# A change to a kernel

A Trainium2 kernel in raw Bass. Each change is traced through the code before it is run; then its result is given, and at the end why.

## The inputs

The reference program's inputs, by name, type and shape:

~~~text
x: float32 [8, 256, 128]
ctx_768: float32 [8, 256, 96]
L0_xattn_Wq: float32 [128, 128]
L0_xattn_Wk: float32 [128, 96]
L0_xattn_Wv: float32 [128, 96]
L0_xattn_Wo: float32 [128, 128]
L0_ffn_gate_w: float32 [128, 8]
L0_ffn_gate_b: float32 [8]
L0_ffn_sw1: float32 [1, 128, 256]
L0_ffn_sb1: float32 [1, 256]
L0_ffn_sw2: float32 [1, 128, 128]
L0_ffn_sb2: float32 [1, 128]
L0_ffn_rw1: float32 [8, 128, 256]
L0_ffn_rb1: float32 [8, 256]
L0_ffn_rw2: float32 [8, 128, 128]
L0_ffn_rb2: float32 [8, 128]
~~~

## The kernel

This version passes the check below. Parts that the changes do not touch are left out, as marked.

~~~python
from contextlib import ExitStack
import concourse.bass as bass
from concourse import mybir
F32 = mybir.dt.float32
F32R = mybir.dt.float32r
ALU = mybir.AluOpType
ACT = mybir.ActivationFunctionType
X = mybir.AxisListType.X
P = 128
EPS = 1e-5
def xattn_moe_kernel(nc, x, ctx, wq, wk, wv, wo, gate_w, gate_b, sw1, sb1, sw2, sb2, rw1, rb1, rw2, rb2, out):
    B, S, D = x.shape
    DC = ctx.shape[2]
    E = rw1.shape[0]
    NX = E + 1
    FF = rw2.shape[1]
    IB = S // P
    CB = 2
    TC = CB * IB
    N = TC * P
    C = B // CB
    assert D == P and FF == P and N == 512 and NX % 3 == 0
    with ExitStack() as stack:
        def sb(name, shape, dt=F32):
            return stack.enter_context(nc.sbuf_tensor(name, shape, dt))
        def sem(name):
            return stack.enter_context(nc.semaphore(name))
        bank = [stack.enter_context(nc.psum_tensor(f"bank{i}", [P, 512], F32)) for i in range(8)]
        x_sb = sb("x_sb", [P, B * IB, D])
        ctx_sb = sb("ctx_sb", [P, B * IB, DC])
        wq_sb, wk_sb, wv_sb, wo_sb = sb("wq_sb", [P, D]), sb("wk_sb", [P, DC]), sb("wv_sb", [P, DC]), sb("wo_sb", [P, D])
# ... lines 32 to 38 stand in the diff
        ident = sb("ident", [P, P])
        mean_of_partitions = sb("mean_of_partitions", [P, P])
# ... lines 41 to 55 stand in the diff
        ln_veps = sb("ln_veps", [P, 2, TC])
        ln_rstd = sb("ln_rstd", [P, TC])
        row_powers = sb("row_powers", [P, 2, 2, TC])
        xn = sb("xn", [P, TC, D])
        x_t = sb("x_t", [P, 2, N])
        ctx_t = sb("ctx_t", [DC, 2, N])
        u_sb = sb("u_sb", [P, 2, N])
        v_sb = sb("v_sb", [P, C, TC, D])
# ... lines 64 to 75 left out
        row_sum = sb("row_sum", [P, CB, IB])
        row_inv = sb("row_inv", [P, CB, IB])
        prob_t = sb("prob_t", [P, CB, IB, S])
        x1 = sb("x1", [P, B * IB, D])
        logits_part = sb("logits_part", [P, TC, E])
        logits = sb("logits", [P, TC, E])
        g_sum, g_inv = sb("g_sum", [P, TC]), sb("g_inv", [P, TC])
        g_z, g_exp, g_p = sb("g_z", [P, TC, E]), sb("g_exp", [P, TC, E]), sb("g_p", [P, TC, E])
        g_best = [sb(f"g_best{k}", [P, TC]) for k in range(2)]
        g_first = [sb(f"g_first{k}", [P, TC]) for k in range(2)]
        g_eq = [sb(f"g_eq{k}", [P, TC, E]) for k in range(2)]
        g_rank = [sb(f"g_rank{k}", [P, TC, E]) for k in range(2)]
        g_hot = [sb(f"g_hot{k}", [P, TC, E]) for k in range(2)]
        g_left, g_mask, g_cw = sb("g_left", [P, TC, E]), sb("g_mask", [P, TC, E]), sb("g_cw", [P, TC, E])
# ... lines 90 to 103 stand in the diff
        dve_order = sem("dve_order")
        ln_var, ln_r, xn_ready = [sem("ln1_var"), sem("ln2_var")], [sem("ln1_r"), sem("ln2_r")], sem("xn_ready")
        xt_ps, xt_sb, ctxt_ps, ctxt_sb = sem("xt_ps"), sem("xt_sb"), sem("ctxt_ps"), sem("ctxt_sb")
        u_ps, u_ready, v_ps, v_ready = sem("u_ps"), sem("u_ready"), sem("v_ps"), sem("v_ready")
        qk_ps, qk_ready = sem("qk_ps"), sem("qk_ready")
        sim_ps, simstat_sb, simavg_ps, simavg_sb = sem("sim_ps"), sem("simstat_sb"), sem("simavg_ps"), sem("simavg_sb")
        simvar_sb, simr_sb, negmax_sb = sem("simvar_sb"), sem("simr_sb"), sem("negmax_sb")
        prob_sb, probt_ps, probt_sb, attn_ps, x1_ready = sem("prob_sb"), sem("probt_ps"), sem("probt_sb"), sem("attn_ps"), sem("x1_ready")
        x2t_ps, x2_head_sb, x2_rest_sb = sem("x2t_ps"), sem("x2_head_sb"), sem("x2_rest_sb")
        lg_ps, lg_sb = sem("lg_ps"), sem("lg_sb")
        mask_sb, pick_ready = sem("mask_sb"), sem("pick_ready")
        gz_sb, gexp_sb, cw_sb, cwt_ps, cwt_sb = sem("gz_sb"), sem("gexp_sb"), sem("cw_sb"), sem("cwt_ps"), sem("cwt_sb")
        a_ps, b_ps, cw_ps, silu_sb, scaled_sb = sem("a_ps"), sem("b_ps"), sem("cw_ps"), sem("silu_sb"), sem("scaled_sb")
        act_sb, y_ps = sem("act_sb"), sem("y_ps")
        out_ps, outt_sb, tok_ps, final_sb = sem("out_ps"), sem("outt_sb"), sem("tok_ps"), sem("final_sb")
        x_dram = x.rearrange("b (p i) d -> p b i d", i=IB)
        ctx_dram = ctx.rearrange("b (p i) d -> p b i d", i=IB)
        out_dram = out.rearrange("(c b) (p i) d -> c p b (i d)", i=IB, b=CB)
        def tiles(c):
            return slice(TC * c, TC * (c + 1))
        def per_token(v, shape):
            return v.unsqueeze(2).broadcast_to(shape)
        HID, CW_B, OUT_B, PROB, LATE = bank[0:3], bank[3], bank[4], bank[5:7], bank[7]
        TOKENS = [CW_B, LATE]
        def early(c):
# ... lines 129 to 153 stand in the diff
            return parts(NX * (c + 1) - 1)
        block = stack.enter_context(nc.Block())
        @block.sync
        def _(sp):
            def load_x(c):
                sp.dma_start(x_sb[:, tiles(c), :].rearrange("p (b i) d -> p b i d", i=IB),
                             x_dram[:, CB * c:CB * (c + 1)]).then_inc(x_in[c], 16)
            def load_ctx(c):
                sp.dma_start(ctx_sb[:, tiles(c), :].rearrange("p (b i) d -> p b i d", i=IB),
                             ctx_dram[:, CB * c:CB * (c + 1)]).then_inc(ctx_in[c], 16)
            load_ctx(0)
# ... lines 165 to 182 stand in the diff
            for c in range(C):
                if len(out_parts(c)) == 1:
                    sp.wait_ge(final_sb, c + 1)
                    sp.dma_start(out_dram[c], x1[:, tiles(c), :].rearrange("p (b i) d -> p b (i d)", i=IB)).then_inc(stored, 16)
                else:
                    for h in range(CB):
                        t = TC * c + IB * h
                        sp.wait_ge(final_sb, c + 1 + h)
                        sp.dma_start(out_dram[c, :, h], x1[:, t:t + IB, :].rearrange("p i d -> p (i d)")).then_inc(stored, 16)
            sp.wait_ge(stored, 16 * (C + 1))
        @block.gpsimd
        def _(pool):
            order = [0]
            def wait_own(ins):
# ... lines 197 to 213 stand in the diff
                    pool.wait_ge(prob_sb, CB * c)
                pool.tensor_tensor(sim_r[:, :], sim_veps[:, :], minus_half[:, 0:CB], ALU.pow).then_inc(simr_sb, 1)
            def split_rests(lo, hi):
                for k, (head, rest, whole) in enumerate(split_list()):
                    if lo <= k < hi:
                        pool.wait_ge(w_heads, k + 1)
                        pool.tensor_tensor(rest, whole, head.bitcast(F32), ALU.subtract).then_inc(w_rests, 1)
            wait_own(pool.memset(minus_half[:, :], -0.5))
# ... lines 222 to 252 stand in the diff
        def _(scalar):
            copy = scalar.copy
            def x_copy(c):
                scalar.wait_ge(xt_ps, c + 1)
                if c >= 2:
                    scalar.wait_ge(sim_ps, CB * (c - 1))
                copy(x_t[:, c % 2, :], early(c)[0][:, :]).then_inc(xt_sb, 1)
            def ctx_copy(c):
                scalar.wait_ge(ctxt_ps, c + 1)
                if c >= 2:
# ... lines 263 to 272 stand in the diff
            def exponentials(c):
# ... lines 274 to 280 stand in the diff
                                                 bias=neg_max[:, IB * j + i:IB * j + i + 1],
                                                 scale=row_scale[:, IB * j + i:IB * j + i + 1],
                                                 accum_out=row_sum[:, j, i:i + 1])
                    last.then_inc(prob_sb, 1)
            def prob_copy(m):
# ... lines 286 to 296 stand in the diff
                    scalar.wait_ge(cw_sb, c)
# ... lines 298 to 306 stand in the diff
                        copy(head, whole).then_inc(w_heads, 1)
            def expert_silu(c, e):
                n, k = NX * c + e, e % 3
# ... lines 310 to 312 left out
                for _, cols in parts(n):
                    scalar.activation(silu[:, k, cols], HID[(2 * n) % 3][:, cols], ACT.Silu, bias=b1_cols[:, 0, e:e + 1]).then_inc(silu_sb, 1)
            def out_bias(c):
                scalar.wait_ge(y_ps, NX * (c + 1) + len(out_parts(c)) - 1)
                if c >= 1:
                    scalar.wait_ge(tok_ps, c)
                for _, cols in out_parts(c):
                    scalar.activation(out_t[:, cols], OUT_B[:, cols], ACT.Identity, bias=sb2_col[:, :]).then_inc(outt_sb, 1)
            for dst, src in ((wk_sb, wk), (wq_sb, wq)):
                scalar.dma_start(dst[:, :], src).then_inc(qk_in, 16)
            for dst, src in ((wo_sb, wo), (wv_sb, wv)):
                scalar.dma_start(dst[:, :], src).then_inc(vo_in, 16)
            ctx_copy(0)
            x_copy(0)
# ... lines 327 to 356 stand in the diff
                x_copy(c)
            def projection_copies(c):
                u_copy(c)
                v_copy(c)
            def prob_copies(c):
                for j in range(CB):
                    prob_copy(CB * c + j)
            pieces = {"input_copies": input_copies, "projection_copies": projection_copies, "exponentials": exponentials,
# ... lines 365 to 379 left out
        def _(dve):
            order = [0]
            def own(ins):
                order[0] += 1
                return ins.then_inc(dve_order, 1)
            def wait_own():
                dve.wait_ge(dve_order, order[0])
            def center_qk():
                dve.wait_ge(qk_ps, 1)
# ... lines 389 to 409 stand in the diff
            def scores_statistics(m):
                j = m % CB
                scores = early(m // CB)[j]
                dve.wait_ge(sim_ps, m + 1)
                if m >= CB:
                    dve.wait_ge(negmax_sb, m // CB)
                for i in range(IB):
                    own(dve.bn_stats(sim_stats[:, IB * j + i].rearrange("p h k -> p (h k)"), scores[:, i * S:(i + 1) * S]))
# ... lines 418 to 421 left out
            def scores_moments(c):
# ... lines 423 to 426 left out
                dve.wait_ge(ln_r[0], c + 1)
# ... lines 428 to 430 left out
                dve.tensor_tensor(sim_mom[:, 1], sim_ex2[:, :, :],
                                  row_powers[:, c % 2, 1, :].unsqueeze(2).broadcast_to([P, TC, 2]), ALU.mult).then_inc(simstat_sb, 1)
            def scores_variance(c):
                dve.wait_ge(simavg_ps, c + 1)
                dve.tensor_reduce(sim_avg[:, :, :].rearrange("p k j -> p (k j)"),
                                  average(c)[:, 0:4 * TC].rearrange("p (g r) -> p g r", r=2 * IB), X, ALU.add).then_inc(simavg_sb, 1)
                dve.wait_ge(simavg_sb, c + 1)
                own(dve.tensor_tensor(sim_avg_sq[:, :], sim_avg[:, 0, :], sim_avg[:, 0, :], ALU.mult))
                wait_own()
                dve.scalar_tensor_tensor(sim_veps[:, :], sim_avg[:, 1, :], EPS, sim_avg_sq[:, :],
                                         ALU.add, ALU.subtract).then_inc(simvar_sb, 1)
            def scores_scale(c):
                dve.wait_ge(simr_sb, c + 1)
                if c >= 1:
                    dve.wait_ge(prob_sb, CB * c)
                own(dve.tensor_tensor(row_scale[:, :].rearrange("p (j i) -> p j i", i=IB),
                                      row_powers[:, c % 2, 0, :].rearrange("p (j i) -> p j i", i=IB),
# ... lines 448 to 474 stand in the diff
                dve.tensor_tensor(logits[:, :, :], sums[:, :, 1, :], logits_part[:, :, :], ALU.add).then_inc(lg_sb, 1)
                dve.wait_ge(lg_sb, c + 1)
                own(dve.tensor_reduce(g_best[0][:, :], logits[:, :, :], X, ALU.max))
# ... lines 478 to 480 left out
                dve.tensor_tensor(g_z[:, :, :], logits[:, :, :], per_token(g_best[0][:, :], full), ALU.subtract).then_inc(gz_sb, 1)
            def router_select(c):
                for k, left in enumerate((logits, g_left)):
# ... lines 484 to 497 left out
                dve.tensor_tensor(g_mask[:, :, :], g_hot[0][:, :, :], g_hot[1][:, :, :], ALU.add).then_inc(mask_sb, 1)
            def router_weights(c):
# ... lines 500 to 511 left out
                dve.tensor_tensor(cw_parts[:, :, 1, :], g_cw[:, :, :], cw_parts[:, :, 0, :], ALU.subtract).then_inc(cw_sb, 1)
            def expert_gate(c, e, between):
                n, k = NX * c + e, e % 3
                for h, cols in parts(n):
                    dve.wait_ge(silu_sb, n + 1 + h)
                    if e >= 1:
                        dve.wait_ge(cw_ps, E * c + e)
                        dve.tensor_tensor(silu[:, k, cols], silu[:, k, cols], CW_B[:, cols], ALU.mult).then_inc(scaled_sb, 1)
                    if h == 0:
                        between()
                    if e >= 1:
                        dve.wait_ge(scaled_sb, E * c + e + h)
# ... lines 524 to 526 left out
                    dve.scalar_tensor_tensor(act[:, k, cols], HID[(2 * n + 1) % 3][:, cols], b1_cols[:, 1, e:e + 1], silu[:, k, cols],
                                             ALU.add, ALU.mult).then_inc(act_sb, 1)
            def final(c):
                rows = x1[:, tiles(c), :].rearrange("p t d -> p (t d)")
                for h, cols in out_parts(c):
                    dve.wait_ge(tok_ps, c + 1 + h)
# ... lines 533 to 541 stand in the diff
                scores_statistics(CB * c + 1)
                scores_moments(c)
                scores_maxima(CB * c)
                scores_maxima(CB * c + 1)
# ... lines 546 to 555 stand in the diff
            router_logits(0)
# ... lines 557 to 564 stand in the diff
            def statistics_1(c):
                scores_statistics(CB * c + 1)
                scores_moments(c)
# ... lines 568 to 574 stand in the diff
                    pieces[piece](c)
            for n in range(NX * C):
                c, e = n // NX, n % NX
# ... lines 578 to 584 left out
        def _(pe):
            def mm(dst, lhs, rhs, start=True, stop=True):
                return pe.matmul(dst, lhs, rhs, start=start, stop=stop, skip_group_check=True)
            def transpose_x(c):
                pe.wait_ge(x_in[c], 16)
                if c >= 2:
                    pe.wait_ge(probt_sb, CB * c - 1)
                for i in range(TC):
                    last = pe.transpose(early(c)[0][:, i * P:(i + 1) * P], x_sb[:, TC * c + i, :], ident[:, :])
                last.then_inc(xt_ps, 1)
            def transpose_ctx(c):
                pe.wait_ge(ctx_in[c], 16)
                if c >= 2:
                    pe.wait_ge(probt_sb, CB * c)
                for i in range(TC):
                    last = pe.transpose(early(c)[1][0:DC, i * P:(i + 1) * P], ctx_sb[:, TC * c + i, :], ident[:, :])
# ... lines 601 to 607 stand in the diff
                    pe.wait_ge(xt_sb, c + 1)
                for i in range(TC):
# ... lines 610 to 620 stand in the diff
                    last.then_inc(sim_ps, 1)
            def scores_average(c):
                pe.wait_ge(simstat_sb, c + 1)
                if c == 0:
                    pe.wait_ge(consts_ready, 1)
                elif c == 1:
                    pe.wait_ge(v_ready, 2)
                else:
# ... lines 629 to 636 stand in the diff
                                                prob[:, j, i, k * P:(k + 1) * P], ident[:, :])
# ... lines 638 to 661 stand in the diff
                    for k, xs in enumerate((x2_head, x2_rest)):
                        last = mm(LATE[:, i * 2 * E:(i + 1) * 2 * E], xs[:, c, i * P:(i + 1) * P],
                                  gate_parts[:, :, :].rearrange("p h e -> p (h e)"), start=k == 0, stop=k == 1)
                last.then_inc(lg_ps, 1)
# ... lines 666 to 675 stand in the diff
                dst = HID[(2 * n + half) % 3]
                cols = slice(half * FF, (half + 1) * FF)
                if half == 0 and n >= 2:
                    pe.wait_ge(act_sb, n - 1)
                if half == 1 and n >= 1:
                    pe.wait_ge(silu_sb, n)
                mm(dst[:, :], w1_head[:, e, cols], x2_head[:, c, :], True, False)
# ... lines 683 to 691 stand in the diff
                    if c == 0:
                        pe.wait_ge(pick_ready, 1)
                if e == 3 and c >= 1:
                    pe.wait_ge(final_sb, c)
                mm(CW_B[:, :], pick[:, e - 1, :], cw_t[:, c, :]).then_inc(cw_ps, 1)
            def down(n):
                c, e, k = n // NX, n % NX, n % 3
                if e == 0 and c >= 1:
# ... lines 700 to 708 stand in the diff
            def to_tokens(c, cw_used):
                pe.wait_ge(scaled_sb, cw_used)
                for h, cols in out_parts(c):
                    pe.wait_ge(outt_sb, c + 1 + h)
                    for i in range(cols.start // P, cols.stop // P):
                        last = pe.transpose(TOKENS[h][:, i * P:(i + 1) * P], out_t[:, i * P:(i + 1) * P], ident[:, :])
                    last.then_inc(tok_ps, 1)
            pe.wait_ge(ident_ready, 1)
            transpose_ctx(0)
            pe.wait_ge(qk_in, 32)
            mm(bank[1][0:DC, 0:D], wk_sb[:, :], wq_sb[:, :]).then_inc(qk_ps, 1)
            transpose_x(0)
            pe.wait_ge(qk_ready, 1)
# ... lines 722 to 739 stand in the diff
            transpose_prob(0)
            attend(0)
# ... lines 742 to 749 stand in the diff
            def project(c):
                project_u(c)
                project_v(c)
            pieces = {"transpose_inputs": transpose_inputs, "project": project, "scores": scores,
                      "scores_average": scores_average, "transpose_prob": transpose_prob, "attend": attend,
                      "transpose_x2": transpose_x2, "router": router, "transpose_cw": transpose_cw}
            def run(n, place):
                for piece, c in due(PE_AT, n, place):
                    pieces[piece](c)
            for n in range(NX * C):
                c, e = n // NX, n % NX
                if c == 0:
                    pe.wait_ge(w_rests, splits_for(e))
                run(n, 0)
                hidden(c, e, 0)
                if e == 3 and c >= 1:
# ... lines 766 to 771 stand in the diff
                run(n, 3)
                if n >= 2:
                    down(n - 2)
# ... lines 775 to 777 left out
            down(NX * C - 2)
            down(NX * C - 1)
# ... lines 780 to 801 left out
~~~

## The check

Each version is built for the chip and then run in the instruction-level simulator with its race detector on. The run must end, and the outputs must be finite and agree with the reference within bounds. A version can fail by a data race, a semaphore race, a deadlock, NaN or inf, wrong values, a read of memory that it has not written, or a refusal by the build. The simulator fills memory that was never written with NaN and refuses most reads of bytes that still belong to an earlier tile. The race detector takes semaphore waits and drains, with what follows from them, as order. Queue order serves between TensorE's matmuls and transposes, except in the row-tile case below; on another engine it does not order a compute instruction's write after an earlier compute instruction's read, whatever the distance. It also counts as data races, when nothing orders them, two engines on one PSUM bank and 32-partition quadrant, reads included; two matmuls from different row tiles of one tiling mode into one bank and quadrant; and two Pool instructions in which different Q7 cores both read or both write the same 16 partitions, the cores being counted from each operand's start partition. A wait on an engine's compute instruction covers its earlier compute instructions. Most reads of SBUF or PSUM bytes last written under another tensor's name are refused, padding included.

## Change 1, to the kernel above

~~~diff
--- before.py
+++ after.py
@@ -32,7 +32,7 @@
         w1_sb = sb("w1_sb", [P, NX, 2 * FF])
         w2_sb = sb("w2_sb", [P, NX, D])
         b1_rows = sb("b1_rows", [NX, 2 * FF])
-        b2_rows = sb("b2_rows", [P, D])
+        b2_rows = sb("b2_rows", [2 * E, D])
         sb2_col = sb("sb2_col", [P, 1])
         gate_w_sb = sb("gate_w_sb", [P, E])
         gate_b_sb = sb("gate_b_sb", [P, E])
@@ -41,15 +41,14 @@
         minus_half = sb("minus_half", [P, 8])
         powers = sb("powers", [P, 2, TC])
         descending = sb("descending", [P, E])
-        pick_f = sb("pick_f", [P, E, P])
-        pick = sb("pick", [P, E, P], F32R)
+        pick = sb("pick", [2 * E, E, P], F32R)
         wo_t = sb("wo_t", [P, D])
         qk_sum = sb("qk_sum", [DC, 1])
         qk_t = sb("qk_t", [DC, D])
         vo_w = sb("vo_w", [DC, D])
         b1_cols = sb("b1_cols", [P, 2, NX])
         w1_head, w1_rest = sb("w1_head", [P, NX, 2 * FF], F32R), sb("w1_rest", [P, NX, 2 * FF], F32R)
-        b2_head, b2_rest = sb("b2_head", [P, D], F32R), sb("b2_rest", [P, D], F32R)
+        b2_head, b2_rest = sb("b2_head", [2 * E, D], F32R), sb("b2_rest", [2 * E, D], F32R)
         gate_parts = sb("gate_parts", [P, 2, E], F32R)
         ln_stats = sb("ln_stats", [P, 2, TC, 6])
         ln_mv = sb("ln_mv", [P, 2, TC, 2])
@@ -90,14 +89,15 @@
         cw_parts = sb("cw_parts", [P, TC, 2, E])
         x2_head = sb("x2_head", [P, C, N], F32R)
         x2_rest = sb("x2_rest", [P, C, N], F32R)
-        cw_t = sb("cw_t", [P, C, N], F32R)
+        cw_t = sb("cw_t", [2 * E, C, N], F32R)
         silu = sb("silu", [P, 3, N])
         act = sb("act", [P, 3, N])
         out_t = sb("out_t", [P, N])
         x_in = [sem(f"x_in{c}") for c in range(C)]
         ctx_in = [sem(f"ctx_in{c}") for c in range(C)]
         qk_in, vo_in = sem("qk_in"), sem("vo_in")
-        ffn_w_in, small_in, stored = sem("ffn_w_in"), sem("small_in"), sem("stored")
+        gate_in, sw1_in, rw1_in, w2_in, b2_in = sem("gate_in"), sem("sw1_in"), sem("rw1_in"), sem("w2_in"), sem("b2_in")
+        small_in, stored = sem("small_in"), sem("stored")
         ident_ready, consts_ready, pool_order = sem("ident_ready"), sem("consts_ready"), sem("pool_order")
         w_heads, w_rests = sem("w_heads"), sem("w_rests")
         setup_ps, setup_sb = sem("setup_ps"), sem("setup_sb")
@@ -129,25 +129,40 @@
             return bank[3:5] if c == 1 else PROB
         def values(c):
             return bank[2 - c] if c <= 1 else PROB[0]
+        def groups(c):
+            return [[0], [1]] if c == 0 else [[0, 1]]
+        def upto(c, g):
+            return g + 1 if c == 0 else c + CB
+        def upto_batch(c, j):
+            return j + 1 if c == 0 else c + CB
+        def done(c):
+            return c + CB
+        def batch_tiles(js):
+            return range(IB * js[0], IB * (js[-1] + 1))
+        def batch_cols(js):
+            return slice(S * js[0], S * (js[-1] + 1))
+        def weights_bank(c):
+            return CW_B if c == 0 else LATE
         def average(c):
             return bank[1] if c == 1 else LATE
         GROUPS = [(0, 1), (1, 3), (3, 6), (6, NX)]
-        ORDER_OF_SPLITS = 2
+        GATE_SPLIT, B2_SPLIT = 1, 2 + len(GROUPS)
         def splits_for(e):
-            return ORDER_OF_SPLITS + (1 + next(g for g, (lo, hi) in enumerate(GROUPS) if lo <= e < hi))
+            return GATE_SPLIT + (1 + next(g for g, (lo, hi) in enumerate(GROUPS) if lo <= e < hi))
         def split_list():
             yield gate_parts[:, 0, :], gate_parts[:, 1, :], gate_w_sb[:, :]
-            yield b2_head[:, :], b2_rest[:, :], b2_rows[:, :]
             for lo, hi in GROUPS:
                 yield w1_head[:, lo:hi, :], w1_rest[:, lo:hi, :], w1_sb[:, lo:hi, :]
+            yield b2_head[:, :], b2_rest[:, :], b2_rows[:, :]
         PE_AT = {'transpose_inputs': [-4, 1], 'project': [-4, 2], 'scores': [-3, 1], 'scores_average': [-1, 4], 'transpose_prob': [1, 3], 'attend': [3, 4], 'transpose_x2': [5, 4], 'router': [7, 0], 'transpose_cw': [10, 3]}
         ACT_AT = {'input_copies': [-4, 1], 'projection_copies': [-4, 1], 'exponentials': [0, 2], 'prob_copies': [2, 2], 'x2_heads': [6, 0], 'router_exp': [9, 1], 'cw_copy': [10, 1]}
         DVE_AT = {'first_statistics': [-8, 0], 'statistics_0': [-4, 2], 'statistics_1': [-2, 0], 'variance': [-1, 1], 'scale': [-1, 2], 'residual': [3, 2], 'second_normalise': [4, 2], 'x2_rests': [5, 1], 'router_logits': [7, 1], 'router_select': [8, 2], 'router_weights': [9, 0]}
         POOL_AT = {'first_rstd': [-9, 1], 'scores_rstd': [-2, 0], 'second_rstd': [4, 0]}
         OPENING = {("exponentials", 1), ("transpose_prob", 1), ("prob_copies", 1), ("router_exp", 0)}
+        EARLIER = 2
         def due(table, n, place):
             return [(piece, c) for piece, (slot, where) in table.items() for c in range(C)
-                    if where == place and (c - 1) * NX + slot == n and (piece, c) not in OPENING]
+                    if where == place and (c - 1) * NX + slot - (EARLIER if c == 1 else 0) == n and (piece, c) not in OPENING]
         def parts(n):
             return [(0, slice(0, N))] if n < NX * C - 1 else [(h, slice(h * N // 2, (h + 1) * N // 2)) for h in range(2)]
         def out_parts(c):
@@ -165,18 +180,17 @@
             load_x(0)
             load_x(1)
             load_ctx(1)
+            sp.dma_start(gate_w_sb[:, :], gate_w).then_inc(gate_in, 16)
+            sp.dma_start(w1_sb[:, 0, :], sw1[0]).then_inc(sw1_in, 16)
             sp.dma_start(b1_rows[0:1, :], sb1).then_inc(small_in, 16)
             sp.dma_start(b1_rows[1:NX, :], rb1).then_inc(small_in, 16)
-            sp.dma_start(sb2_col[:, :], sb2.rearrange("a d -> d a")).then_inc(small_in, 16)
+            sp.dma_start(w1_sb[:, 1:NX, :], rw1.rearrange("e d f -> d e f")).then_inc(rw1_in, 16)
             sp.dma_start(gate_b_sb[:, :], gate_b.partition_broadcast(P)).then_inc(small_in, 16)
-            sp.wait_ge(consts_ready, 1)
-            sp.dma_start(b2_rows[0:E, :], rb2).then_inc(small_in, 16)
-            sp.dma_start(b2_rows[E:2 * E, :], rb2).then_inc(small_in, 16)
-            sp.dma_start(gate_w_sb[:, :], gate_w).then_inc(small_in, 16)
-            sp.dma_start(w1_sb[:, 0, :], sw1[0]).then_inc(ffn_w_in, 16)
-            sp.dma_start(w2_sb[:, 0, :], sw2[0]).then_inc(ffn_w_in, 16)
-            sp.dma_start(w1_sb[:, 1:NX, :], rw1.rearrange("e d f -> d e f")).then_inc(ffn_w_in, 16)
-            sp.dma_start(w2_sb[:, 1:NX, :], rw2.rearrange("e f d -> f e d")).then_inc(ffn_w_in, 16)
+            sp.dma_start(w2_sb[:, 0, :], sw2[0]).then_inc(w2_in, 16)
+            sp.dma_start(w2_sb[:, 1:NX, :], rw2.rearrange("e f d -> f e d")).then_inc(w2_in, 16)
+            sp.dma_start(b2_rows[0:E, :], rb2).then_inc(b2_in, 16)
+            sp.dma_start(b2_rows[E:2 * E, :], rb2).then_inc(b2_in, 16)
+            sp.dma_start(sb2_col[:, :], sb2.rearrange("a d -> d a")).then_inc(b2_in, 16)
             for c in range(2, C):
                 load_x(c)
                 load_ctx(c)
@@ -197,17 +211,19 @@
                 order[0] += 1
                 ins.then_inc(pool_order, 1)
                 pool.wait_ge(pool_order, order[0])
-            def rstd(which, c):
-                pool.wait_ge(ln_var[which], c + 1)
-                if which == 0:
-                    if c >= 2:
-                        pool.wait_ge(negmax_sb, c - 1)
-                    pool.tensor_tensor(row_powers[:, c % 2], ln_veps[:, 0, :].unsqueeze(1).broadcast_to([P, 2, TC]),
-                                       powers[:, :, :], ALU.pow).then_inc(ln_r[0], 1)
-                else:
-                    if c >= 1:
-                        pool.wait_ge(xn_ready, c)
-                    pool.tensor_tensor(ln_rstd[:, :], ln_veps[:, 1, :], minus_half[:, 0:TC], ALU.pow).then_inc(ln_r[1], 1)
+            def first_rstd(c):
+                pool.wait_ge(ln_var[0], c + 1)
+                if c >= 2:
+                    pool.wait_ge(negmax_sb, c - 1)
+                pool.tensor_tensor(row_powers[:, c % 2], ln_veps[:, 0, :].unsqueeze(1).broadcast_to([P, 2, TC]),
+                                   powers[:, :, :], ALU.pow).then_inc(ln_r[0], 1)
+            def second_rstd(c, g):
+                js = groups(c)[g]
+                pool.wait_ge(ln_var[1], upto(c, g))
+                if c >= 1:
+                    pool.wait_ge(xn_ready, done(c - 1))
+                t = slice(IB * js[0], IB * (js[-1] + 1))
+                pool.tensor_tensor(ln_rstd[:, t], ln_veps[:, 1, t], minus_half[:, t], ALU.pow).then_inc(ln_r[1], 1)
             def scores_rstd(c):
                 pool.wait_ge(simvar_sb, c + 1)
                 if c >= 1:
@@ -222,31 +238,27 @@
             wait_own(pool.memset(ident[:, :], 0.0))
             pool.affine_select(out=ident[:, :], in_=ident[:, :], compare_op=ALU.not_equal, fill=1.0, base=0,
                                pattern=[[-1, P]], channel_multiplier=1).then_inc(ident_ready, 1)
-            wait_own(pool.memset(b2_rows[:, :], 0.0))
             pool.memset(mean_of_partitions[:, :], 1.0 / (2 * IB * P)).then_inc(consts_ready, 1)
             pool.memset(powers[:, 0, :], -0.5)
             wait_own(pool.memset(powers[:, 1, :], -1.0))
-            rstd(0, 0)
             for k in range(E):
                 pool.memset(descending[:, k:k + 1], float(E - k)).then_inc(consts_ready, 1)
-            rstd(0, 1)
-            pool.memset(cw_t[:, :, :].bitcast(F32), 0.0).then_inc(consts_ready, 1)
-            wait_own(pool.memset(pick_f[:, :, :], 0.0))
-            for base in (0, -E):
-                wait_own(pool.affine_select(out=pick_f[:, :, :], in_=pick_f[:, :, :], compare_op=ALU.not_equal, fill=1.0,
-                                            base=base, pattern=[[-1, E], [0, P]], channel_multiplier=1))
-            pool.sem_inc(consts_ready, 1)
+            first_rstd(0)
+            first_rstd(1)
             scores_rstd(0)
             split_rests(0, 2)
-            split_rests(2, 4)
-            rstd(1, 0)
+            second_rstd(0, 0)
+            second_rstd(0, 1)
             scores_rstd(1)
-            pieces = {"first_rstd": lambda c: rstd(0, c), "second_rstd": lambda c: rstd(1, c), "scores_rstd": scores_rstd}
+            split_rests(2, 3)
+            pieces = {"first_rstd": first_rstd, "second_rstd": lambda c: second_rstd(c, 0), "scores_rstd": scores_rstd}
             for n in range(NX * C):
                 for piece, c in due(POOL_AT, n, 0):
                     pieces[piece](c)
-                if n in (0, 2):
-                    split_rests(4 + n // 2, 5 + n // 2)
+                if n in (0, 1):
+                    split_rests(3 + n, 4 + n)
+                    if n == 1:
+                        split_rests(5, 6)
                 for piece, c in due(POOL_AT, n, 1):
                     pieces[piece](c)
         @block.scalar
@@ -263,10 +275,11 @@
                     scalar.wait_ge(v_ps, c - 1)
                 copy(ctx_t[:, c % 2, :], early(c)[1][0:DC, :]).then_inc(ctxt_sb, 1)
             def u_copy(c):
-                scalar.wait_ge(u_ps, c + 1)
-                if c >= 2:
-                    scalar.wait_ge(sim_ps, CB * (c - 1))
-                scalar.mul(u_sb[:, c % 2, :], early(c)[1][:, :], 1.0 / D).then_inc(u_ready, 1)
+                for g, js in enumerate(groups(c)):
+                    scalar.wait_ge(u_ps, upto(c, g))
+                    if c >= 2:
+                        scalar.wait_ge(sim_ps, CB * (c - 1))
+                    scalar.mul(u_sb[:, c % 2, batch_cols(js)], early(c)[1][:, batch_cols(js)], 1.0 / D).then_inc(u_ready, 1)
             def v_copy(c):
                 scalar.wait_ge(v_ps, c + 1)
                 copy(v_sb[:, c].rearrange("p t d -> p (t d)"), values(c)[:, :]).then_inc(v_ready, 1)
@@ -274,7 +287,7 @@
                 scalar.wait_ge(negmax_sb, c + 1)
                 if c >= 1:
                     scalar.wait_ge(probt_ps, CB * c)
-                    scalar.wait_ge(x1_ready, c)
+                    scalar.wait_ge(x1_ready, done(c - 1))
                 for j in range(CB):
                     for i in range(IB):
                         last = scalar.activation(prob[:, j, i, :], early(c)[j][:, i * S:(i + 1) * S], ACT.Exp,
@@ -286,11 +299,12 @@
                 j = m % CB
                 scalar.wait_ge(probt_ps, m + 1)
                 if m >= CB:
-                    scalar.wait_ge(attn_ps, m // CB)
+                    scalar.wait_ge(attn_ps, done(m // CB - 1))
                 copy(prob_t[:, j].rearrange("p k q -> p (k q)"), PROB[j][:, :]).then_inc(probt_sb, 1)
             def x2_heads(c):
-                scalar.wait_ge(x2t_ps, c + 1)
-                copy(x2_head[:, c, :], LATE[:, :]).then_inc(x2_head_sb, 1)
+                for g, js in enumerate(groups(c)):
+                    scalar.wait_ge(x2t_ps, upto(c, g))
+                    copy(x2_head[:, c, batch_cols(js)], LATE[:, batch_cols(js)]).then_inc(x2_head_sb, 1)
             def router_exp(c):
                 scalar.wait_ge(gz_sb, c + 1)
                 if c >= 1:
@@ -298,9 +312,7 @@
                 scalar.activation(g_exp[:, :, :], g_z[:, :, :], ACT.Exp).then_inc(gexp_sb, 1)
             def cw_copy(c):
                 scalar.wait_ge(cwt_ps, c + 1)
-                if c == 0:
-                    scalar.wait_ge(consts_ready, 2 + E)
-                copy(cw_t[0:2 * E, c, :], LATE[0:2 * E, :]).then_inc(cwt_sb, 1)
+                copy(cw_t[:, c, :], weights_bank(c)[0:2 * E, :]).then_inc(cwt_sb, 1)
             def split_heads(lo, hi):
                 for k, (head, _, whole) in enumerate(split_list()):
                     if lo <= k < hi:
@@ -327,30 +339,32 @@
             u_copy(0)
             scalar.wait_ge(setup_ps, 1)
             copy(wo_t[:, :], bank[0][:, 0:D]).then_inc(setup_sb, 1)
-            ctx_copy(1)
             scalar.wait_ge(setup_ps, 2)
             copy(vo_w[:, :], bank[0][0:DC, D:2 * D]).then_inc(setup_sb, 1)
+            ctx_copy(1)
             x_copy(1)
+            v_copy(0)
             u_copy(1)
-            v_copy(0)
+            scalar.wait_ge(gate_in, 16)
+            split_heads(0, 1)
+            scalar.wait_ge(sw1_in, 16)
+            split_heads(1, 2)
+            exponentials(0)
             v_copy(1)
-            scalar.wait_ge(small_in, 16 * 7)
+            prob_copy(0)
+            prob_copy(1)
+            scalar.wait_ge(small_in, 16 * 3)
             scalar.wait_ge(setup_ps, 3)
             copy(b1_cols[:, :, :].rearrange("p h e -> p (h e)"), bank[0][:, 0:2 * NX]).then_inc(setup_sb, 1)
-            split_heads(0, 2)
-            exponentials(0)
-            prob_copy(0)
-            prob_copy(1)
-            scalar.wait_ge(ffn_w_in, 64)
-            split_heads(2, 4)
-            scalar.wait_ge(consts_ready, 3 + E)
-            copy(pick[:, :, :], pick_f[:, :, :]).then_inc(pick_ready, 1)
-            split_heads(4, 5)
+            scalar.wait_ge(rw1_in, 16)
+            split_heads(2, 3)
             x2_heads(0)
             exponentials(1)
             prob_copy(2)
             prob_copy(3)
             router_exp(0)
+            split_heads(3, 5)
+            scalar.wait_ge(b2_in, 16 * 3)
             split_heads(5, 6)
             def input_copies(c):
                 ctx_copy(c)
@@ -389,21 +403,23 @@
                 own(dve.tensor_reduce(qk_sum[:, :], bank[1][0:DC, 0:D], X, ALU.add))
                 wait_own()
                 dve.tensor_scalar(qk_t[:, :], bank[1][0:DC, 0:D], float(D), qk_sum[:, :], ALU.mult, ALU.subtract).then_inc(qk_ready, 1)
-            def ln_statistics(which, c, src):
-                for i in range(TC):
+            def ln_moments(which, c, src, ts):
+                for i in ts:
                     own(dve.bn_stats(ln_stats[:, which, i, :], src[:, TC * c + i, :]))
-                wait_own()
-                for i in range(TC):
+            def ln_variance(which, c, ts):
+                wait_own()
+                for i in ts:
                     own(dve.bn_aggr(ln_mv[:, which, i, :], ln_stats[:, which, i, :]))
                 wait_own()
                 if c >= 1:
-                    dve.wait_ge(ln_r[which], c)
-                dve.tensor_scalar(ln_veps[:, which, :], ln_mv[:, which, :, 1], EPS, None, ALU.add).then_inc(ln_var[which], 1)
-            def second_normalise(c):
-                dve.wait_ge(ln_r[1], c + 1)
-                if c >= 1:
-                    dve.wait_ge(x2t_ps, c)
-                for i in range(TC):
+                    dve.wait_ge(ln_r[which], c if which == 0 else done(c - 1))
+                t = slice(ts[0], ts[-1] + 1)
+                dve.tensor_scalar(ln_veps[:, which, t], ln_mv[:, which, t, 1], EPS, None, ALU.add).then_inc(ln_var[which], 1)
+            def second_normalise(c, g):
+                dve.wait_ge(ln_r[1], upto(c, g))
+                if c >= 1:
+                    dve.wait_ge(x2t_ps, done(c - 1))
+                for i in batch_tiles(groups(c)[g]):
                     last = dve.tensor_scalar(xn[:, i, :], x1[:, TC * c + i, :], ln_mv[:, 1, i, 0:1],
                                              ln_rstd[:, i:i + 1], ALU.subtract, ALU.mult)
                 last.then_inc(xn_ready, 1)
@@ -448,27 +464,32 @@
                                       sim_r[:, :].unsqueeze(2).broadcast_to([P, CB, IB]), ALU.mult))
                 wait_own()
                 dve.scalar_tensor_tensor(neg_max[:, :], row_max[:, :], -1.0, row_scale[:, :], ALU.mult, ALU.mult).then_inc(negmax_sb, 1)
-            def residual(c):
-                dve.wait_ge(prob_sb, CB * (c + 1))
-                own(dve.reciprocal(row_inv[:, :, :], row_sum[:, :, :]))
-                wait_own()
-                dve.wait_ge(attn_ps, c + 1)
-                for i in range(TC):
+            def residual(c, g):
+                js = groups(c)[g]
+                dve.wait_ge(prob_sb, CB * c + js[-1] + 1)
+                own(dve.reciprocal(row_inv[:, js[0]:js[-1] + 1, :], row_sum[:, js[0]:js[-1] + 1, :]))
+                wait_own()
+                dve.wait_ge(attn_ps, upto(c, g))
+                for i in batch_tiles(js):
                     last = dve.scalar_tensor_tensor(x1[:, TC * c + i, :], LATE[:, i * D:(i + 1) * D],
                                                     row_inv[:, i // IB, i % IB:i % IB + 1], x_sb[:, TC * c + i, :],
                                                     ALU.mult, ALU.add)
                 last.then_inc(x1_ready, 1)
-            def second_statistics(c):
-                dve.wait_ge(x1_ready, c + 1)
-                ln_statistics(1, c, x1)
+            def second_statistics(c, g):
+                dve.wait_ge(x1_ready, upto(c, g))
+                ts = batch_tiles(groups(c)[g])
+                ln_moments(1, c, x1, ts)
+                ln_variance(1, c, ts)
             def x2_rests(c):
-                dve.wait_ge(x2_head_sb, c + 1)
-                dve.tensor_tensor(x2_rest[:, c, :], LATE[:, :], x2_head[:, c, :].bitcast(F32), ALU.subtract).then_inc(x2_rest_sb, 1)
+                for g, js in enumerate(groups(c)):
+                    cols = batch_cols(js)
+                    dve.wait_ge(x2_head_sb, upto(c, g))
+                    dve.tensor_tensor(x2_rest[:, c, cols], LATE[:, cols], x2_head[:, c, cols].bitcast(F32), ALU.subtract).then_inc(x2_rest_sb, 1)
             full = [P, TC, E]
             def router_logits(c):
                 sums = LATE[:, 0:TC * 2 * E].rearrange("p (t h e) -> p t h e", t=TC, h=2)
                 if c == 0:
-                    dve.wait_ge(small_in, 16 * 7)
+                    dve.wait_ge(small_in, 16 * 3)
                 dve.wait_ge(lg_ps, c + 1)
                 own(dve.tensor_tensor(logits_part[:, :, :], sums[:, :, 0, :], gate_b_sb[:, :].unsqueeze(1).broadcast_to(full), ALU.add))
                 wait_own()
@@ -533,9 +554,17 @@
                     dve.tensor_tensor(rows[:, cols], TOKENS[h][:, cols], rows[:, cols], ALU.add).then_inc(final_sb, 1)
             def first_statistics(c):
                 dve.wait_ge(x_in[c], 16)
-                ln_statistics(0, c, x_sb)
-            first_statistics(0)
+                ln_moments(0, c, x_sb, range(TC))
+                ln_variance(0, c, range(TC))
+            dve.wait_ge(ident_ready, 1)
+            rows16 = [2 * E, E, P]
+            dve.tensor_tensor(pick[:, :, :], ident[0:2 * E, 0:E].unsqueeze(2).broadcast_to(rows16),
+                              ident[0:2 * E, E:2 * E].unsqueeze(2).broadcast_to(rows16), ALU.add).then_inc(pick_ready, 1)
+            dve.wait_ge(x_in[0], 16)
+            ln_moments(0, 0, x_sb, range(0, IB))
             center_qk()
+            ln_moments(0, 0, x_sb, range(IB, TC))
+            ln_variance(0, 0, range(TC))
             first_statistics(1)
             for c in range(2):
                 scores_statistics(CB * c)
@@ -546,10 +575,12 @@
                 if c == 0:
                     scores_variance(0)
                     scores_scale(0)
-            residual(0)
-            second_statistics(0)
+            for g in range(CB):
+                residual(0, g)
+                second_statistics(0, g)
             scores_variance(1)
-            second_normalise(0)
+            for g in range(CB):
+                second_normalise(0, g)
             scores_scale(1)
             x2_rests(0)
             dve.wait_ge(consts_ready, 1 + E)
@@ -557,8 +588,8 @@
             router_select(0)
             dve.wait_ge(setup_sb, 3)
             def attention_output(c):
-                residual(c)
-                second_statistics(c)
+                residual(c, 0)
+                second_statistics(c, 0)
             def statistics_0(c):
                 scores_statistics(CB * c)
                 scores_maxima(CB * c)
@@ -568,7 +599,7 @@
                 scores_maxima(CB * c + 1)
             pieces = {"first_statistics": first_statistics, "statistics_0": statistics_0, "statistics_1": statistics_1,
                       "variance": scores_variance, "scale": scores_scale, "residual": attention_output,
-                      "second_normalise": second_normalise, "x2_rests": x2_rests,
+                      "second_normalise": lambda c: second_normalise(c, 0), "x2_rests": x2_rests,
                       "router_logits": router_logits, "router_select": router_select, "router_weights": router_weights}
             def run(n, place):
                 for piece, c in due(DVE_AT, n, place):
@@ -601,7 +632,8 @@
                 last.then_inc(ctxt_ps, 1)
             def project_u(c):
                 pe.wait_ge(ctxt_sb, c + 1)
-                mm(early(c)[1][:, :], qk_t[:, :], ctx_t[:, c % 2, :]).then_inc(u_ps, 1)
+                for js in groups(c):
+                    mm(early(c)[1][:, batch_cols(js)], qk_t[:, :], ctx_t[:, c % 2, batch_cols(js)]).then_inc(u_ps, 1)
             def project_v(c):
                 pe.wait_ge(ctxt_sb, c + 1)
                 if c >= 2:
@@ -610,11 +642,11 @@
                     last = mm(values(c)[:, i * D:(i + 1) * D], ctx_t[:, c % 2, i * P:(i + 1) * P], vo_w[:, :])
                 last.then_inc(v_ps, 1)
             def scores(c):
-                pe.wait_ge(u_ready, c + 1)
                 pe.wait_ge(xt_sb, c + 1)
                 if c >= 2:
                     pe.wait_ge(v_ready, c + 1)
                 for j in range(CB):
+                    pe.wait_ge(u_ready, upto_batch(c, j) if c == 0 and j == 0 else done(c))
                     for i in range(IB):
                         q = (IB * j + i) * P
                         last = mm(early(c)[j][:, i * S:(i + 1) * S], x_t[:, c % 2, q:q + P], u_sb[:, c % 2, j * S:(j + 1) * S])
@@ -629,8 +661,8 @@
                     pe.wait_ge(lg_sb, c)
                 mm(average(c)[:, 0:4 * TC], mean_of_partitions[:, :], sim_mom[:, :, :, :].rearrange("p k t h -> p (k t h)")).then_inc(simavg_ps, 1)
             def transpose_prob(c):
-                pe.wait_ge(prob_sb, CB * (c + 1))
                 for j in range(CB):
+                    pe.wait_ge(prob_sb, CB * c + j + 1)
                     for k in range(IB):
                         for i in range(IB):
                             last = pe.transpose(PROB[j][:, k * S + i * P:k * S + (i + 1) * P],
@@ -638,24 +670,28 @@
                     last.then_inc(probt_ps, 1)
             def attend(c):
                 pe.wait_ge(v_ready, c + 1)
-                if c >= 1:
+                if c == 1:
+                    pe.wait_ge(lg_sb, 1)
+                elif c >= 2:
                     pe.wait_ge(cwt_sb, c)
-                for j in range(CB):
-                    pe.wait_ge(probt_sb, CB * c + j + 1)
-                    for i in range(IB):
-                        for k in range(IB):
-                            last = mm(LATE[:, (IB * j + i) * D:(IB * j + i + 1) * D], prob_t[:, j, k, i * P:(i + 1) * P],
-                                      v_sb[:, c, IB * j + k, :], start=k == 0, stop=k == IB - 1)
-                last.then_inc(attn_ps, 1)
+                for js in groups(c):
+                    for j in js:
+                        pe.wait_ge(probt_sb, CB * c + j + 1)
+                        for i in range(IB):
+                            for k in range(IB):
+                                last = mm(LATE[:, (IB * j + i) * D:(IB * j + i + 1) * D], prob_t[:, j, k, i * P:(i + 1) * P],
+                                          v_sb[:, c, IB * j + k, :], start=k == 0, stop=k == IB - 1)
+                    last.then_inc(attn_ps, 1)
             def transpose_x2(c):
-                pe.wait_ge(xn_ready, c + 1)
-                pe.wait_ge(x1_ready, c + 1)
-                for i in range(TC):
-                    last = pe.transpose(LATE[:, i * P:(i + 1) * P], xn[:, i, :], ident[:, :])
-                last.then_inc(x2t_ps, 1)
+                for g, js in enumerate(groups(c)):
+                    pe.wait_ge(xn_ready, upto(c, g))
+                    pe.wait_ge(x1_ready, upto(c, g))
+                    for i in batch_tiles(js):
+                        last = pe.transpose(LATE[:, i * P:(i + 1) * P], xn[:, i, :], ident[:, :])
+                    last.then_inc(x2t_ps, 1)
             def router(c):
-                pe.wait_ge(x2_head_sb, c + 1)
-                pe.wait_ge(x2_rest_sb, c + 1)
+                pe.wait_ge(x2_head_sb, done(c))
+                pe.wait_ge(x2_rest_sb, done(c))
                 if c == 0:
                     pe.wait_ge(w_rests, 1)
                 for i in range(TC):
@@ -666,10 +702,12 @@
             def transpose_cw(c):
                 pe.wait_ge(cw_sb, c + 1)
                 pe.wait_ge(lg_sb, c + 1)
-                if 2 <= c + 1 < C:
+                if c == 0:
+                    pe.wait_ge(prob_sb, 2 * CB)
+                elif c + 1 < C:
                     pe.wait_ge(simavg_sb, c + 2)
                 for i in range(TC):
-                    last = pe.transpose(LATE[0:2 * E, i * P:(i + 1) * P], cw_parts[:, i].rearrange("p h e -> p (h e)"), ident[:, :])
+                    last = pe.transpose(weights_bank(c)[0:2 * E, i * P:(i + 1) * P], cw_parts[:, i].rearrange("p h e -> p (h e)"), ident[:, :])
                 last.then_inc(cwt_ps, 1)
             def hidden(c, e, half):
                 n = NX * c + e
@@ -683,9 +721,7 @@
                 mm(dst[:, :], w1_head[:, e, cols], x2_rest[:, c, :], False, False)
                 mm(dst[:, :], w1_rest[:, e, cols], x2_head[:, c, :], False, True).then_inc((a_ps, b_ps)[half], 1)
             def spread_cw(c, e):
-                if E * c + e == 1:
-                    pe.wait_ge(prob_sb, 2 * CB)
-                else:
+                if E * c + e > 1:
                     pe.wait_ge(scaled_sb, E * c + e - 1)
                 if e == 1:
                     pe.wait_ge(cwt_sb, c + 1)
@@ -700,9 +736,11 @@
                     pe.wait_ge(outt_sb, c)
                 if e == 1:
                     if c == 0:
-                        pe.wait_ge(w_rests, 2)
+                        pe.wait_ge(w_rests, B2_SPLIT)
                     mm(OUT_B[:, :], b2_head[:, :], cw_t[:, c, :], False, False)
                     mm(OUT_B[:, :], b2_rest[:, :], cw_t[:, c, :], False, False)
+                if n == 0:
+                    pe.wait_ge(w2_in, 32)
                 for h, cols in parts(n):
                     pe.wait_ge(act_sb, n + 1 + h)
                     mm(OUT_B[:, cols], w2_sb[:, e, :], act[:, k, cols], e == 0, e == NX - 1).then_inc(y_ps, 1)
@@ -722,18 +760,18 @@
             project_u(0)
             pe.wait_ge(vo_in, 32)
             pe.transpose(bank[0][:, 0:D], wo_sb[:, :], ident[:, :]).then_inc(setup_ps, 1)
-            transpose_ctx(1)
             scores(0)
             pe.wait_ge(setup_sb, 1)
             mm(bank[0][0:DC, D:2 * D], wv_sb[:, :], wo_t[:, :]).then_inc(setup_ps, 1)
+            transpose_ctx(1)
             transpose_x(1)
             pe.wait_ge(setup_sb, 2)
             project_v(0)
             project_u(1)
-            project_v(1)
             scores_average(0)
             scores(1)
-            pe.wait_ge(small_in, 16 * 7)
+            project_v(1)
+            pe.wait_ge(small_in, 16 * 3)
             for h in range(2):
                 last = pe.transpose(bank[0][:, h * NX:(h + 1) * NX], b1_rows[:, h * FF:(h + 1) * FF], ident[0:NX, 0:NX])
             last.then_inc(setup_ps, 1)
@@ -742,8 +780,8 @@
             scores_average(1)
             transpose_x2(0)
             router(0)
-            transpose_prob(1)
             pe.wait_ge(setup_sb, 3)
+            pe.wait_ge(simavg_sb, 2)
             def transpose_inputs(c):
                 transpose_ctx(c)
                 transpose_x(c)
@@ -766,6 +804,8 @@
                     to_tokens(c - 1, E * c + e - 1)
                 run(n, 1)
                 hidden(c, e, 1)
+                if n == 0:
+                    transpose_prob(1)
                 run(n, 2)
                 if e not in (0, 1, 3):
                     spread_cw(c, e)
~~~

### Trace

1. Hunks in order.
- Allocations: `b2_rows`, `pick`, `b2_head`, `b2_rest` and `cw_t` shrink to `2 * E` partitions, and `pick_f` goes.
- Semaphores: `ffn_w_in` and part of `small_in` become `gate_in`, `sw1_in`, `rw1_in`, `w2_in`, `b2_in`.
- Helpers: `groups`, `upto`, `done`, `batch_cols` and `weights_bank` arrive, the split order changes, and `EARLIER` shifts chunk 1.
- SP: the DMA order changes and the `consts_ready` wait goes.
- Pool: `rstd` is divided, and the zero fills and `pick_f` work go.
- ACT: `u_copy` and `x2_heads` run per group; `cw_copy` reads `weights_bank(c)`; the opening is reordered.
- DVE: `pick` is built from `ident`; residual, second statistics, normalise and `x2_rests` run per group.
- PE: `project_u`, `attend` and `transpose_x2` increment per group; `transpose_cw` uses `CW_B` for chunk 0; `transpose_prob(1)` moves into slot n = 0.

2. Sizes first. `assert N == 512` with TC = 4 gives P = 128, IB = 2, CB = 2, S = 256. `GROUPS` has four entries, so the split list is gate 1, groups 2 to 5, b2 6. `splits_for(0)` is 1 + 1 = 2, and the last group gives 5. `B2_SPLIT` is 6, matching `yield b2_head` now being last. These counts agree.

3. Is `pick` the same matrix, and are its bytes written before use? The old selects set 1 where p = e or p = e + E. The new sum `ident[0:2E, 0:E]` plus `ident[0:2E, E:2E]` gives exactly that on 2E rows. DVE waits `ident_ready`. Both inputs start at partition 0, so the Trainium skill's warning about two SBUF inputs in different quadrants does not bite. PE still has `pe.wait_ge(pick_ready, 1)`.

4. Do the smaller tensors lose needed zero rows? `b2_rows` is now filled entirely by the two DMAs of E rows, with `b2_in` at 48 before `split_heads(5, 6)`. `cw_t[:, c, :]` is written in full by `cw_copy`. Nothing unwritten is read, so the removed memsets leave no hole.

5. Do the DMA counts close? `small_in` now carries b1 twice and gate_b, so 48 is its total. `w2_in` reaches 32 and PE waits 32 before the first `down`. `gate_in`, `sw1_in` and `rw1_in` each carry 16 and are waited at 16. `consts_ready` reaches 1 + E, and DVE waits `1 + E`.

6. Per-group values: for c = 0, `upto` is 1, then 2; for c = 1 it is 3; for c = 2 it is 4. `done(0)` is 2. `prob_copy(2)` waits `attn_ps` 2, which `attend(0)` reaches by two increments. The score waits on `u_ready` are 1, 2, then 3 for both j of chunk 1. The numbers agree with the producers.

7. `project_u(0)` runs `for js in groups(c): mm(early(c)[1][:, batch_cols(js)], ...).then_inc(u_ps, 1)`. `early(0)` is `PROB`, so `early(0)[1]` is bank[6]. The first trip writes columns 0:256 of bank[6] and sets `u_ps` to 1; the second writes columns 256:512 of the same bank and sets 2. No wait stands between them on PE.

8. ACT runs `u_copy(0)`: for g = 0 it does `scalar.wait_ge(u_ps, upto(c, g))`, which is 1, then `scalar.mul(u_sb[:, c % 2, batch_cols(js)], early(c)[1][:, batch_cols(js)], ...)`. That reads columns 0:256 of bank[6], on all 128 partitions. Can the second matmul be on the bank then? Nothing makes the read wait for `u_ps` 2, and nothing makes the second matmul wait for `u_ready`. The first PE wait on `u_ready` is in `scores(0)`, after both matmuls.

9. Do disjoint columns rescue it? The Trainium skill's PSUM page says that a collision goes by bank and 32-partition quadrant, not by address, and that a TensorE write beside a ScalarE read at disjoint columns raises it. The check counts two engines on one bank and quadrant. The second matmul writes the same 128 partitions, so all four quadrants are shared. The pair is unordered: a race. The old single matmul with `u_ps` at c + 1 had no second write there.

10. Is it an isolated slip? `attend(0)` writes LATE columns 0:256, increments `attn_ps` to 1, then for j = 1 waits only `probt_sb` 2 and writes LATE columns 256:512. DVE `residual(0, 0)` waits `attn_ps` 1 and reads LATE. PE never waits `x1_ready` before j = 1, so that pair is unordered as well.

11. `transpose_x2(0)` repeats the pattern: group 0 sets `x2t_ps` 1, ACT `x2_heads` reads LATE columns 0:256, and group 1 waits only `xn_ready` 2 and `x1_ready` 2. Further, DVE `x2_rests` reads LATE for g = 0 after `x2_head_sb` 1, while ACT may read LATE for g = 1. The check counts reads against reads too.

12. Banks moved by the change: `transpose_cw(0)` into bank[3] waits `prob_sb` 4, after `exponentials(1)` has read it, and `spread_cw` at e = 1 waits `cwt_sb`. `hidden(0, 0, 1)` writes bank[1] after `simavg_sb` 2. `attend(1)` waits `lg_sb` 1 before LATE. These are ordered.

13. Could a deadlock come first? PE's opening up to `scores(0)` needs `ident_ready` from Pool, `qk_ready` from DVE, `ctxt_sb` 1, `xt_sb` 1 and `u_ready` from ACT, and `vo_in` and the other input DMAs, none needing later PE work. `transpose_prob(1)` at n = 0 needs `prob_sb` 3 and 4; `exponentials(1)` needs `probt_ps` 2, `x1_ready` 2 and `negmax_sb` 2, each produced before the loop. `prob_copy(2)` then lets ACT reach `split_heads(3, 5)`, which PE first needs at n = 3. `down(1)` needs `w_rests` 6, which Pool gives at n = 1 after `ln_var[0]` 3 from DVE's n = 1. No cycle shows in the printed lines. Some expert-loop lines are left out, but they do not bear on `project_u`.

14. Build legality: `tensor_tensor` into an F32R SBUF tensor is the form `x2_rest` already takes, and the 16-partition matmul operands start at partition 0. No refusal is seen.

15. Weighing: the bank[6] pair of `project_u(0)` and `u_copy(0)` comes first and has no order on any schedule; LATE shows the same fault at least three more times. Sizes, counts and data content hold. The forecast is a data race reported as a PSUM bank conflict between TensorE's second `project_u` matmul and ScalarE's first `u_copy` read.

Verdict before the run: it fails with a data race (chance of passing: 4 in 100).

### Result

The version failed with a data race.

~~~text
PsumBankConflict: PSUM bank conflict (core 0): Activation READ(bank6) and the earlier PE WRITE(bank6) both use PSUM bank 6, partitions 0-31, and nothing orders them: the earlier instruction is PE instruction #11 and engine Activation is only synchronized with PE instructions through #10.
Prior Instruction I-1145 :  PE Matmult out=[dt.float32@bank6_set+256:[[512, 128], [1, 256]]] in=[dt.float32@ctx_t_set+256:[[1024, 96], [1, 256]], dt.float32@qk_t_set:[[128, 96], [1, 128]]] start_tensor_calc=True stop_tensor_calc=True tile_size=(128, 128) tile_position=(0, 0)  update:S[u_ps]++1
Current Instruction I-160 : ACT Activation wait:S[u_ps]>=1 out=[dt.float32@u_sb_set:[[1024, 128], [1, 256]]] in=[dt.float32@bank6_set:[[512, 128], [1, 256]], 0, 0.0078125, 0] func=ActivationFunctionType.Identity  update:S[u_ready]++1
~~~

## Trying a fix

Steps 7 to 9 found it: PE #11 is `project_u(0)`'s second matmul, ACT I-160 the first `u_copy` read, synchronized only through #10. Steps 10 and 11 name the LATE twins. Each second group must wait for the first's reader; `transpose_cw(1)` likely deadlocks too.

~~~diff
--- before.py
+++ after.py
@@ -633,5 +633,7 @@
             def project_u(c):
                 pe.wait_ge(ctxt_sb, c + 1)
-                for js in groups(c):
+                for g, js in enumerate(groups(c)):
+                    if g >= 1:
+                        pe.wait_ge(u_ready, g)
                     mm(early(c)[1][:, batch_cols(js)], qk_t[:, :], ctx_t[:, c % 2, batch_cols(js)]).then_inc(u_ps, 1)
             def project_v(c):
@@ -660,4 +662,6 @@
                 else:
                     pe.wait_ge(lg_sb, c)
+                    if c == 2:
+                        pe.wait_ge(cwt_sb, c)
                 mm(average(c)[:, 0:4 * TC], mean_of_partitions[:, :], sim_mom[:, :, :, :].rearrange("p k t h -> p (k t h)")).then_inc(simavg_ps, 1)
             def transpose_prob(c):
@@ -675,5 +679,7 @@
                 elif c >= 2:
                     pe.wait_ge(cwt_sb, c)
-                for js in groups(c):
+                for g, js in enumerate(groups(c)):
+                    if g >= 1:
+                        pe.wait_ge(x1_ready, g)
                     for j in js:
                         pe.wait_ge(probt_sb, CB * c + j + 1)
@@ -685,4 +691,6 @@
             def transpose_x2(c):
                 for g, js in enumerate(groups(c)):
+                    if g >= 1:
+                        pe.wait_ge(x2_rest_sb, g)
                     pe.wait_ge(xn_ready, upto(c, g))
                     pe.wait_ge(x1_ready, upto(c, g))
@@ -705,5 +713,5 @@
                 if c == 0:
                     pe.wait_ge(prob_sb, 2 * CB)
-                elif c + 1 < C:
+                elif 2 <= c < C - 1:
                     pe.wait_ge(simavg_sb, c + 2)
                 for i in range(TC):
~~~

The three waits order both groups; `x2_rest_sb` 1 also separates DVE's first read from ACT's second. Their producers need nothing PE issues later. `EARLIER` puts `transpose_cw(1)` at n = 8, place 3, likely before `scores_average(2)` at place 4, whose `simavg_sb` 3 it awaited if C exceeds 2. The patch lets it go first and makes the average wait `cwt_sb` 2. Left-out waits, and the 16-row matmuls in OUT_B, remain the risk. Chance of passing: 80 in 100.

The patched version passed the check.

The pass confirms that the patched version is ordered in the simulator; it was not run on a chip. The waits cure the fault, but each second group now starts after the first group's reader, so that overlap is given up. Holding each first read until the second write is counted would also order the writes against the reads, but `x2_rests`' first read of LATE and `x2_heads`' second would then still need a wait between them. The `transpose_cw(1)` deadlock rests on left-out lines (where place 4 runs) and on C; its two hunks were not tested alone.

## Why change 1 failed

The rule comes from the Trainium skill's PSUM page and the check: two engines must not use one PSUM bank and 32-partition quadrant unordered, whatever the columns. The passing kernel had one matmul and one `u_ps` increment before the whole copy.

A second fault was likely there if C is at least 3: a wait must not stand in an engine's queue ahead of the work that its increment depends on. Before the change, `scores_average(2)` came at n = NX - 1 and `transpose_cw(1)` at n = 10, which is later if NX is 9. The LATE write that now comes second must wait for the reader of the first, hence `cwt_sb` 2.

A chip would be harmed if the accesses overlapped: that page measured `PSUM_COLLISION` and wrong data for a TensorE write with a ScalarE read (not run here).

The trace in hindsight. The forecast of the trace was right; steps 7 to 9 decided it, by the real cause. Step 13's "No cycle shows in the printed lines" does not hold up if C is at least 3: with `EARLIER` 2, `transpose_cw(1)` falls at n = 8, place 3, and waits `simavg_sb` 3. `scores_average(2)`, which that needs, falls at n = NX - 1, at least 8, place 4, likely later in PE's queue. No run showed this hang. Step 13's "DVE's n = 1" uses NX = 9, which follows from `NX = E + 1` and the printed input shapes. The LATE races of steps 10 and 11 were never reported by a run; the patched version orders them with `x1_ready` and `x2_rest_sb`.

To carry over. When one PSUM fill is split into pieces with an increment each, check that the reader of the first piece shares no bank and quadrant with the next write, or with another engine's read of the next piece, unless a wait orders them. When pieces are moved earlier in a schedule, re-check every wait against the new queue order.
